# A change to a kernel

A Trainium2 kernel in Tile for eight cores. Each change is traced through the code before it is run; then its result is given, and at the end why.

## The inputs

From the reference program:

~~~python
kernel_name = 'mk_sandwich_d1_jaxref_r8_02f88b'
~~~

The reference program's inputs, by name, type and shape, before any split over the cores:

~~~text
L0_attn_x: bfloat16 [8, 512, 128]
L0_attn_W_in: bfloat16 [128, 128]
L0_attn_W_router: bfloat16 [4, 128]
L0_attn_W_kv: bfloat16 [256, 128]
L0_attn_W_beta: bfloat16 [128, 128]
L0_attn_b_beta: bfloat16 [4, 32]
L0_attn_W_q: bfloat16 [32, 128]
L0_attn_W_out: bfloat16 [128, 32]
L0_ffn_w1_w: bfloat16 [512, 128]
L0_ffn_w1_s: bfloat16 [512]
L0_ffn_w2_w: bfloat16 [512, 128]
L0_ffn_w2_s: bfloat16 [512]
L0_ffn_h1_w: bfloat16 [512, 512]
L0_ffn_h1_s: bfloat16 [512]
L0_ffn_h2_w: bfloat16 [512, 512]
L0_ffn_h2_s: bfloat16 [512]
L0_ffn_w3_w: bfloat16 [128, 512]
L0_ffn_w3_s: bfloat16 [128]
~~~

## The kernel

This version passes the check below.

~~~python
import numpy as np
import concourse.bass as bass
from concourse import mybir
from contextlib import ExitStack
dt = mybir.dt
A = mybir.AluOpType
F = mybir.ActivationFunctionType
AX = mybir.AxisListType.X
T = 512
NB = 4
NS = 32
WS = [96, 96, 96, 104, 120]
WO = [0, 96, 192, 288, 392]
NW = len(WS)
WM = max(WS)
G = 4
PC = 24
HD = 12
f32, f16, bf16 = dt.float32, dt.float16, dt.bfloat16
def input_shard_spec():
    return {"L0_attn_x": (("core_a", "core_b", "hbm"), None, None)}
def kernel(tc, ins, outs):
    nc = tc.nc
    x_in = ins["L0_attn_x"]
    g = lambda k: ins[k][:]
    V, S, PE, GP, SP = nc.vector, nc.scalar, nc.tensor, nc.gpsimd, nc.sync
    with ExitStack() as es:
        cst = es.enter_context(tc.sbuf_pool(name="cst", bufs=1))
        big = es.enter_context(tc.sbuf_pool(name="big", bufs=1))
        dram = es.enter_context(tc.tile_pool(name="dram", bufs=1, space=bass.MemoryType.DRAM))
        sps = es.enter_context(tc.psum_pool(name="sps", bufs=1))
        mps = es.enter_context(tc.psum_pool(name="mps", bufs=2))
        hps = es.enter_context(tc.psum_pool(name="hps", bufs=1))
        rps = [sps.tile([128, 512], f32, name=f"ps{k}")[:, 0:NS] for k in range(1)]
        def bank(dtype=f32, name="bank"):
            return mps.tile([128, 2048 // (4 if dtype == f32 else 2)], dtype, name=name, bufs=3 if name == "bank" else 2)
        def pbank(dtype=f32):
            return bank(dtype, "pbank")
        xs = big.tile([128, 4, 128], bf16, name="xs")
        xsrc = x_in[0].rearrange("(c p) d -> p c d", p=128)
        SP.dma_start(out=xs[:, 0], in_=xsrc[:, 0])
        misc = np.zeros((128, 128 + 120 + 122 + 1 + 16), np.float32)
        misc[:, 0:128] = np.eye(128)
        misc[:120, 128:248] = np.arange(120)[:, None] <= np.arange(120)[None, :]
        misc[:, 248:370] = np.arange(122)[None, :]
        misc[:, 370] = np.arange(128)
        misc[:, 371:387] = (np.arange(4)[None, :] < np.arange(4)[:, None]).reshape(1, 16)
        miscd = nc.inline_tensor(np.ascontiguousarray(misc))
        miscf = cst.tile([128, 387], f32, name="miscf")
        SP.dma_start(out=miscf[:, 0:128], in_=miscd[:, 0:128])
        GP.dma_start(out=miscf[:, 128:387], in_=miscd[:, 128:387])
        ident = miscf[:, 0:128]
        iotap = miscf[:, 370:371]
        trimask = miscf[:, 371:387]
        m16 = cst.tile([128, 370], f16, name="m16")
        ident16 = m16[:, 0:128]
        tri16 = m16[:, 128:248]
        iota0 = m16[:, 248:370]
        identb = cst.tile([128, 128], bf16, name="identb")
        V.tensor_copy(identb[:], ident)
        Mt = [big.tile([128, WM // 2, 2, 128], f16, name=f"M{h}") for h in range(2)]
        hist = big.tile([128, WM + 1, NS], f16, name="hist")
        histT = big.tile([128, 128, NS], f16, name="histT")
        Slast = big.tile([128, NS], f16, name="Slast")
        xres = big.tile([WM, NW, 128], bf16, name="xres")
        woT = big.tile([128, 128], f32, name="woT")
        w1s = big.tile([128, 1, 512], bf16, name="w1s")
        w2s = big.tile([128, 1, 512], bf16, name="w2s")
        h1s = big.tile([128, 4, 512], bf16, name="h1s")
        h2s = big.tile([128, 4, 512], bf16, name="h2s")
        w3s = big.tile([128, 4, 128], bf16, name="w3s")
        s3b = big.tile([128, 128], bf16, name="s3b")
        wkvT = big.tile([128, NB, 64], bf16, name="wkvT")
        wbT = big.tile([128, 128], bf16, name="wbT")
        bb = big.tile([128, 128], bf16, name="bb")
        qtok = big.tile([WM, NW, NS], f32, name="qtok")
        smh = big.tile([WM, NW, NB], f32, name="smh")
        act = big.tile([WM, NW, NB], f16, name="act")
        uw16 = big.tile([WM, NW, NB], f16, name="uw16")
        xtok = big.tile([WM, NW, 128], f16, name="xtok")
        mine = big.tile([WM, NW, 128], bf16, name="mine")
        halfm = big.tile([128, 4], f32, name="halfm")
        neghalf = big.tile([128, 4], f32, name="neghalf")
        V.memset(halfm[:], 0.5)
        V.memset(neghalf[:], -0.5)
        warm = big.tile([128, 1], f32, name="warm")
        GP.tensor_tensor(warm[:], halfm[:, 0:1], halfm[:, 0:1], op=A.pow)
        scrA = [dram.tile([NB, W, 2, NS], f16, name=f"scrA{w}") for w, W in enumerate(WS)]
        scrB = [dram.tile([NB, W, 2, NS], f16, name=f"scrB{w}") for w, W in enumerate(WS)]
        hd = [dram.tile([128, 128, NS], f16, name=f"hd{k}") for k in range(2)]
        sv = {}
        def rsqrt(pool, var, P, n, nm, eps=1e-5):
            v = pool.tile([128, n], f32, name=nm + "v")
            r = pool.tile([128, n], f32, name=nm + "r")
            V.tensor_scalar(v[0:P], var, eps, None, op0=A.add)
            sv["pow"] = GP.tensor_tensor(r[0:P], v[0:P], neghalf[0:P, 0:n], op=A.pow)
            return r
        wk = es.enter_context(tc.sbuf_pool(name="wk", bufs=2))
        wk1 = es.enter_context(tc.sbuf_pool(name="wk1", bufs=1))
        rot = {
            nm: [wk1.tile([128, NS], f16, name=f"{nm}{k}") for k in range(4)] for nm in ("U", "dZ", "th", "ct")
        }
        pst = es.enter_context(tc.sbuf_pool(name="pst", bufs=1))
        es2 = es.enter_context(ExitStack())
        stp = es2.enter_context(tc.sbuf_pool(name="stp", bufs=2))
        pes = es.enter_context(ExitStack())
        pro = pes.enter_context(tc.sbuf_pool(name="pro", bufs=1))
        wnat = pro.tile([128, 5, 128], bf16, name="wnat")
        S.dma_start(out=wnat[:, 0], in_=g("L0_attn_W_in")[:, :])
        SP.dma_start(out=wnat[0:32, 4], in_=g("L0_attn_W_q")[:, :])
        SP.dma_start(out=wnat[32:36, 4], in_=g("L0_attn_W_router")[:, :])
        S.dma_start(out=wnat[:, 1:3], in_=g("L0_attn_W_kv").rearrange("(a p) d -> p a d", p=128))
        S.dma_start(out=wnat[:, 3], in_=g("L0_attn_W_beta")[:, :])
        SP.dma_start(out=xs[:, 1:4], in_=xsrc[:, 1:4])
        S.dma_start(out=bb[:], in_=g("L0_attn_b_beta").rearrange("n i -> (n i)").partition_broadcast(128))
        wout = pro.tile([128, 32], bf16, name="wout")
        SP.dma_start(out=wout[:], in_=g("L0_attn_W_out")[:, :])
        st = pro.tile([128, 4, 6], f32, name="st")
        mv = pro.tile([128, 4, 2], f32, name="mv")
        xh = pro.tile([128, 4, 128], f32, name="xh")
        xhT = pro.tile([128, 512], f32, name="xhT")
        th0 = xh[:].rearrange("p c d -> p (c d)")
        xp = pro.tile([128, 560], f32, name="xp")
        winT = pro.tile([128, 128], f32, name="winT")
        wrq = pro.tile([128, 36], f32, name="wrq")
        lg = pro.tile([WM, NW, 4], f32, name="lg")
        mx = pro.tile([WM, NW], f32, name="mx")
        sm = pro.tile([WM, NW, 4], f32, name="sm")
        sms = pro.tile([WM, NW], f32, name="sms")
        cmp = pro.tile([WM, NW, 4, 4], f32, name="cmp")
        eq = pro.tile([WM, NW, 4, 4], f32, name="eq")
        rk = pro.tile([WM, NW, 4], f32, name="rk")
        uw = pro.tile([WM, NW, 4], f32, name="uw")
        def project(c0, c1, nm):
            for c in range(c0, c1):
                V.bn_stats(st[:, c], xs[:, c])
                V.bn_aggr(mv[:, c], st[:, c])
            rstd = rsqrt(pro, mv[:, c0:c1, 1], 128, c1 - c0, nm)
            pxt = bank()
            for c in range(c0, c1):
                V.tensor_scalar(
                    xh[:, c], xs[:, c], mv[:, c, 0:1], rstd[:, c - c0 : c - c0 + 1], op0=A.subtract, op1=A.mult
                )
                PE.transpose(pxt[:, c * 128 : (c + 1) * 128], xh[:, c], ident)
            r = slice(c0 * 128, c1 * 128)
            S.copy(xhT[:, r], pxt[:, r])
            pxp = bank()
            PE.matmul(pxp[:, r], winT[:], xhT[:, r], start=True, stop=True)
            S.activation(th0[:, r], pxp[:, r], F.Tanh, scale=0.5)
            V.scalar_tensor_tensor(xp[:, r], th0[:, r], 1.0, pxp[:, r], op0=A.add, op1=A.mult)
        def route(w0, w1):
            n_ = w1 - w0
            ws = slice(w0, w1)
            plq = bank()
            for w in range(w0, w1):
                PE.matmul(
                    plq[0:WM, w * 36 : w * 36 + 36], xp[:, WO[w] : WO[w] + WM], wrq[:], start=True, stop=True
                )
            lq = plq[0:WM, w0 * 36 : w1 * 36].rearrange("p (w c) -> p w c", c=36)
            V.tensor_copy(lg[:, ws], lq[:, :, 32:36])
            S.copy(qtok[:, ws], lq[:, :, 0:32])
            B4 = [WM, n_, 4]
            V.tensor_reduce(mx[:, ws], lg[:, ws], axis=AX, op=A.max)
            V.tensor_tensor(sm[:, ws], lg[:, ws], mx[:, ws].unsqueeze(2).to_broadcast(B4), op=A.subtract)
            S.activation(sm[:, ws], sm[:, ws], F.Exp)
            lgm = lg[:, ws].unsqueeze(2).to_broadcast([WM, n_, 4, 4])
            lgn = lg[:, ws].unsqueeze(3).to_broadcast([WM, n_, 4, 4])
            V.tensor_tensor(cmp[:, ws], lgm, lgn, op=A.is_gt)
            V.tensor_tensor(eq[:, ws], lgm, lgn, op=A.is_equal)
            eqf = eq[:, ws].rearrange("p c n m -> p c (n m)")
            V.tensor_tensor(eqf, eqf, trimask[0:WM].unsqueeze(1).to_broadcast([WM, n_, 16]), op=A.mult)
            V.tensor_tensor(cmp[:, ws], cmp[:, ws], eq[:, ws], op=A.add)
            V.tensor_reduce(rk[:, ws], cmp[:, ws], axis=AX, op=A.add)
            V.tensor_scalar(act[:, ws], rk[:, ws], 1.5, None, op0=A.is_lt)
            V.tensor_reduce(sms[:, ws], sm[:, ws], axis=AX, op=A.add)
            V.reciprocal(sms[:, ws], sms[:, ws])
            V.tensor_tensor(sm[:, ws], sm[:, ws], sms[:, ws].unsqueeze(2).to_broadcast(B4), op=A.mult)
            V.tensor_tensor(uw[:, ws], sm[:, ws], act[:, ws], op=A.mult)
            V.tensor_reduce(sms[:, ws], uw[:, ws], axis=AX, op=A.add)
            V.tensor_scalar(sms[:, ws], sms[:, ws], 1e-8, None, op0=A.add)
            V.reciprocal(sms[:, ws], sms[:, ws])
            V.tensor_tensor(uw16[:, ws], uw[:, ws], sms[:, ws].unsqueeze(2).to_broadcast(B4), op=A.mult)
            V.tensor_scalar(smh[:, ws], sm[:, ws], 0.5, None, op0=A.mult)
        def tokens(w):
            pxk = bank()
            PE.transpose(pxk[0:WM, 0:128], xp[:, WO[w] : WO[w] + WM], ident)
            S.copy(xtok[:, w], pxk[0:WM, 0:128])
        pwt = bank(bf16)
        PE.transpose(pwt[:, 0:128], wnat[:, 0], identb[:])
        PE.transpose(pwt[:, 128:164], wnat[0:36, 4], identb[0:36, 0:36])
        V.tensor_copy(winT[:], pwt[:, 0:128])
        V.tensor_scalar(wrq[:], pwt[:, 128:164], 0.5, None, op0=A.mult)
        V.tensor_copy(m16[:], miscf[:, 0:370])
        project(0, 1, "rx0")
        with tc.issue_after(sv["pow"].ins):
            for a in range(0, WM // 2, 12):
                GP.memset(Mt[0][:, a : a + 12].rearrange("p a b c -> p (a b c)").bitcast(f32), 0.0)
        tokens(0)
        route(0, 1)
        pwu = pbank(bf16)
        for a in range(3):
            PE.transpose(pwu[:, a * 128 : (a + 1) * 128], wnat[:, 1 + a], identb[:])
        V.tensor_scalar(wkvT[:].rearrange("p n k -> p (n k)"), pwu[:, 0:256], 0.5, None, op0=A.mult)
        V.tensor_scalar(wbT[:], pwu[:, 256:384], 0.5, None, op0=A.mult)
        def rest():
            V.memset(xp[:, 512:560], 0.0)
            project(1, 4, "rx1")
            for w in range(1, NW):
                tokens(w)
            route(1, NW)
            S.activation(warm[0:WM], sm[:, NW - 1, 0:1], F.Gelu)
            wo4 = pro.tile([128, 4, 32], bf16, name="wo4")
            V.tensor_copy(wo4[:], wout[:].unsqueeze(1).to_broadcast([128, 4, 32]))
            pwo = bank(bf16)
            PE.transpose(pwo[:, 0:128], wo4[:].rearrange("p a b -> p (a b)"), identb[:])
            V.tensor_copy(woT[:], pwo[:, 0:128])
        V.memset(Slast[:], 0.0)
        win = {}
        def prep(w):
            W = WS[w]
            WG = W + 1
            d = {}
            win[w] = d
            pcb = pbank()
            pc = pcb[:, 480:484]
            PE.matmul(pc[0:W], tri16[0:W, 0:W], act[0:W, w], start=True, stop=True)
            for n in range(4):
                PE.matmul(
                    pcb[:, n * W : (n + 1) * W],
                    act[0:W, w, n : n + 1].to_broadcast([W, 128]),
                    tri16[0:W, 0:W],
                    start=True,
                    stop=True,
                )
            yield
            posA = wk.tile([WM, 4], f32, name="posA")
            V.tensor_tensor(posA[0:W], pc[0:W], act[0:W, w], op=A.mult)
            pcv = pcb[:, 0 : 4 * W].rearrange("p (n t) -> p n t", n=4)
            cm = wk.tile([1, 1], f32, name="cm")
            ci = wk.tile([1, 1], dt.int32, name="ci")
            V.tensor_reduce(cm[:], pcv[0:1, :, W - 1], axis=AX, op=A.max)
            Gm = wk1.tile([WM, 4, WM + 2], f16, name="Gm")
            yield
            d["ci"] = ci
            V.tensor_copy(ci[:], cm[:])
            pos = wk.tile([128, 4 * WM], f16, name="pos", bufs=1)
            S.copy(pos[:, 0 : 4 * W], pcb[:, 0 : 4 * W])
            for n in range(4):
                V.tensor_scalar(
                    Gm[0:W, n, 0:WG], iota0[0:W, 0:WG], posA[0:W, n : n + 1], None, op0=A.is_equal
                )
                yield
            px = pbank()
            for n in range(4):
                PE.matmul(px[:, n * W : n * W + W], xtok[0:W, w], Gm[0:W, n, 1:WG], start=True, stop=True)
            pw = px[:, 480:488].rearrange("p (z n) -> p z n", z=2)
            for n in range(4):
                for z in range(2):
                    PE.matmul(
                        pw[0:W, z, n : n + 1],
                        Gm[0:W, n, 1 - z : 1 - z + W],
                        uw16[0:W, w, n : n + 1],
                        start=True,
                        stop=True,
                    )
            yield
            xc = wk1.tile([128, 4 * WM], f16, name="xc")
            S.copy(xc[:, 0 : 2 * W], px[:, 0 : 2 * W])
            oh = wk.tile([128, 4, WM], f16, name="oh", bufs=3)
            d["oh"] = oh
            yield
            S.copy(xc[:, 2 * W : 4 * W], px[:, 2 * W : 4 * W])
            wc = wk.tile([WM, 2, 4], f32, name="wc")
            V.tensor_copy(wc[0:W], pw[0:W])
            yield
            xcn = lambda n: xc[:, n * W : n * W + W]
            pk = pbank()
            for n in range(4):
                PE.matmul(pk[0:W, n * 64 : n * 64 + 64], xcn(n), wkvT[:, n], start=True, stop=True)
            for n in range(4):
                PE.matmul(
                    pk[0:W, 256 + n * 32 : 288 + n * 32],
                    xcn(n),
                    wbT[:, n * 32 : n * 32 + 32],
                    start=True,
                    stop=True,
                )
            wb = wk1.tile([WM, 2, 4, 32], f32, name="wb")
            V.tensor_copy(
                wb[0:W].rearrange("p z n i -> p (z n) i"),
                wc[0:W].rearrange("p z n -> p (z n)").unsqueeze(2).to_broadcast([W, 8, 32]),
            )
            yield
            kv = pk[0:W, 0:256].rearrange("p (n k j) -> p n k j", n=4, k=2)
            ksq = wk1.tile([WM, 4, 32], f32, name="ksq")
            S.activation(ksq[0:W], kv[:, :, 0], F.Square)
            yield
            ss = wk.tile([WM, 4], f32, name="ss")
            V.tensor_reduce(ss[0:W], ksq[0:W], axis=AX, op=A.add)
            nrm = wk.tile([WM, 4], f32, name="nrm")
            GP.tensor_tensor(nrm[0:W], ss[0:W], halfm[0:W], op=A.pow)
            yield
            zb = wk1.tile([WM, 128], f32, name="zb")
            V.tensor_tensor(zb[0:W], pk[0:W, 256:384], bb[0:W], op=A.add)
            yield
            tA = wk1.tile([WM, 4, 2, 32], f16, name="tA")
            tB = wk1.tile([WM, 4, 2, 32], f16, name="tB")
            S.activation(zb[0:W], zb[0:W], F.Tanh, scale=0.5)
            yield
            z4 = zb[0:W].rearrange("p (n i) -> p n i", n=4)
            V.tensor_scalar(zb[0:W], zb[0:W], 0.5, 0.5, op0=A.mult, op1=A.add)
            S.mul(tB[0:W, :, 0], kv[:, :, 1], -1.0)
            yield
            V.tensor_tensor(tA[0:W, :, 0], z4, wb[0:W, 1], op=A.mult)
            yield
            V.tensor_tensor(tA[0:W, :, 1], z4, tA[0:W, :, 0], op=A.subtract)
            SP.dma_start(
                out=scrA[w][:].rearrange("n p q i -> p n (q i)"), in_=tA[0:W].rearrange("p n q i -> p n (q i)")
            )
            yield
            V.tensor_scalar(nrm[0:W], nrm[0:W], 1e-6, None, op0=A.add)
            yield
            V.reciprocal(nrm[0:W], nrm[0:W])
            yield
            kn = wk.tile([WM, 4, 32], f16, name="kn")
            sv["kn"] = V.tensor_tensor(
                kn[0:W], kv[:, :, 0], nrm[0:W].unsqueeze(2).to_broadcast([W, 4, 32]), op=A.mult
            )
            yield
            (V.tensor_copy if w == 0 else S.copy)(tB[0:W, :, 1], kn[0:W])
            SP.dma_start(
                out=scrB[w][:].rearrange("n p q i -> p n (q i)"), in_=tB[0:W].rearrange("p n q i -> p n (q i)")
            )
            ptk = pbank(f16)
            PE.transpose(ptk[:, 0:W], kn[0:W].rearrange("p n i -> p (n i)"), ident16[0:W, 0:W])
            ptw = pbank()
            PE.transpose(ptw[:, 0:W], wb[0:W, 0].rearrange("p n i -> p (n i)"), ident[0:W, 0:W])
            yield
            kncol = wk.tile([128, WM], f16, name="kncol")
            wkcol = wk.tile([128, WM], f16, name="wkcol")
            okcol = wk.tile([128, WM], f16, name="okcol")
            wcol = wk.tile([128, WM], f32, name="wcol")
            omw = wk.tile([128, WM], f32, name="omw")
            S.mul(kncol[:, 0:W], ptk[:, 0:W], -1.0)
            S.copy(wcol[:, 0:W], ptw[:, 0:W])
            yield
            V.memset(wkcol[:, 0:1], 0.0)
            V.tensor_tensor(wkcol[:, 1:W], kncol[:, 1:W], wcol[:, 0 : W - 1], op=A.mult)
            GP.tensor_tensor(okcol[:, 0:W], kncol[:, 0:W], wkcol[:, 0:W], op=A.subtract)
            GP.tensor_scalar(omw[:, 0:W], wcol[:, 0:W], -1.0, 1.0, op0=A.mult, op1=A.add)
            d.update(kncol=kncol, wkcol=wkcol, okcol=okcol, wcol=wcol, omw=omw)
            d["bcb"] = wk.tile([128, WM, 2, NS], f16, name="bcb")
            d["KV"] = wk.tile([128, WM, NS], f16, name="KV")
            d["mc"] = {}
            d["ready"] = True
            yield
            for n in range(4):
                V.tensor_scalar(oh[:, n, 0:W], pos[:, n * W : n * W + W], iotap, None, op0=A.is_equal)
                yield
        def fetchb(w, a, b):
            SP.dma_start(
                out=win[w]["bcb"][:, a:b].rearrange("p t q i -> p (t q i)"),
                in_=scrA[w][:, a:b].rearrange("n t q i -> n (t q i)").unsqueeze(1).to_broadcast([4, 32, (b - a) * 64]),
            )
        def fetch(w, a, b):
            d = win[w]
            H = WS[w] // 2
            half = int(a >= H)
            if ("stg", half) not in d:
                d["stg", half] = stp.tile([128, WM // 2, 2, NS], f16, name="stg")
            SP.dma_start(
                out=d["stg", half][:, a - half * H : b - half * H].rearrange("p t q i -> p (t q i)"),
                in_=scrB[w][:, a:b].rearrange("n t q i -> n (t q i)").unsqueeze(1).to_broadcast([4, 32, (b - a) * 64]),
            )
        def build(w, a, b):
            d = win[w]
            L = b - a
            H = WS[w] // 2
            half = int(a >= H)
            stg = d["stg", half][:, a - half * H : b - half * H]
            mc = stp.tile([128, PC, 2, NS], f16, name="mc")
            d["mc"][a] = mc
            h = (L + 1) // 2
            for lo, hi in ((0, h), (h, L)):
                cb = lambda c: c[:, a + lo : a + hi].unsqueeze(2).to_broadcast([128, hi - lo, NS])
                GP.tensor_tensor(d["KV"][:, a + lo : a + hi], stg[:, lo:hi, 0], cb(d["kncol"]), op=A.mult)
                yield
                GP.tensor_tensor(mc[:, lo:hi, 1], stg[:, lo:hi, 1], cb(d["wkcol"]), op=A.mult)
                yield from idle(2)
                GP.tensor_tensor(mc[:, lo:hi, 0], stg[:, lo:hi, 1], cb(d["okcol"]), op=A.mult)
                yield from idle(2)
        def build0(b):
            d = win[0]
            stg = d["stg", 0]
            V.tensor_tensor(
                d["KV"][:, 0:b], stg[:, 0:b, 0], d["kncol"][:, 0:b].unsqueeze(2).to_broadcast([128, b, NS]), op=A.mult
            )
            for E, z, c in ((V, 0, "okcol"), (GP, 1, "wkcol")):
                for n in range(4):
                    sl = slice(32 * n, 32 * n + 32)
                    E.tensor_tensor(
                        Mt[0][sl, 0:b, z, sl],
                        stg[sl, 0:b, 1],
                        d[c][sl, 0:b].unsqueeze(2).to_broadcast([32, b, NS]),
                        op=A.mult,
                    )
        def idle(n):
            for _ in range(n):
                yield
        def spread(w, a, b):
            H = WS[w] // 2
            h = 0 if a < H else 1
            mc = win[w]["mc"][a]
            for n in range(4):
                sl = slice(32 * n, 32 * n + 32)
                SP.dma_start(out=Mt[h][sl, a - h * H : b - h * H, :, sl], in_=mc[sl, 0 : b - a])
        def pieces(w, half):
            W = WS[w]
            lo, hi = (0, W // 2) if half == 0 else (W // 2, W)
            return [(a, min(a + PC, hi)) for a in range(lo, hi, PC)]
        def step(w, s, last):
            d = win[w]
            W = WS[w]
            H = W // 2
            M = Mt[0][:, s] if s < H else Mt[1][:, s - H]
            bcb = d["bcb"]
            prev = sv["S1"]
            pt = rps[0]
            U, dZ, th, ct = (rot[nm][s % 4][:] for nm in ("U", "dZ", "th", "ct"))
            PE.matmul(pt, ident16, d["KV"][:, s], start=True, stop=False)
            if s == 0:
                dZ0 = rot["dZ"][3][:]
                V.tensor_tensor(dZ0, prev, bcb[:, 0, 1], op=A.mult)
                PE.matmul(pt, M[:, 0], prev, start=False, stop=False)
                PE.matmul(pt, ident16, dZ0, start=False, stop=True)
            else:
                PE.matmul(pt, M[:, 0], sv["S2"], start=False, stop=False)
                PE.matmul(pt, ident16, sv["dZ"], start=False, stop=False)
                PE.matmul(pt, M[:, 1], sv["th"], start=False, stop=False)
                PE.matmul(pt, ident16, sv["ct"], start=False, stop=True)
            if s < W - 1:
                V.tensor_tensor(dZ, prev, bcb[:, s + 1, 1], op=A.mult)
            S.activation(th, pt, F.Tanh)
            S.activation(U, prev, F.Copy, scale=d["omw"][:, s : s + 1])
            if s < W - 1:
                V.tensor_tensor(ct, th, bcb[:, s + 1, 0], op=A.mult)
            if s == 0:
                S.copy(hist[:, 0], prev)
            dst = hist[:, s + 1]
            V.scalar_tensor_tensor(dst, th, d["wcol"][:, s : s + 1], U, op0=A.mult, op1=A.add)
            if last:
                V.scalar_tensor_tensor(Slast[:], th, d["wcol"][:, s : s + 1], U, op0=A.mult, op1=A.add)
            sv.update(S2=prev, S1=dst, th=th, dZ=dZ, ct=ct)
        def flush(w, a, b):
            SP.dma_start(out=hd[w % 2][a:b].rearrange("q p i -> p q i"), in_=hist[:, a:b])
        def stats(src, P):
            st_ = wk.tile([128, 6], f32, name="lnst")
            mv_ = wk.tile([128, 2], f32, name="lnmv")
            V.bn_stats(st_[0:P], src)
            yield
            V.bn_aggr(mv_[0:P], st_[0:P])
            yield
            return mv_[0:P, 0:1], rsqrt(wk, mv_[0:P, 1:2], P, 1, "ln")[0:P]
        def layernorm(src, dst, P):
            mean, r_ = yield from stats(src, P)
            yield from idle(2)
            V.tensor_scalar(dst, src, mean, r_, op0=A.subtract, op1=A.mult)
        def layernorm_add(src, dst, P, add):
            mean, r_ = yield from stats(src, P)
            yc = wk1.tile([WM, 128], f32, name="yc")
            V.tensor_scalar(yc[0:P], src, mean, None, op0=A.subtract)
            yield from idle(2)
            V.scalar_tensor_tensor(dst, yc[0:P], r_, add, op0=A.mult, op1=A.add)
        def hload(w, a, b):
            SP.dma_start(out=histT[a:b], in_=hd[w % 2][a:b])
        def prods(P):
            return [pst.tile([128, NS // 2, NB, NS], f16, name=f"prod{k}")[0:P] for k in range(2)]
        def readout(w, sq):
            W = WS[w]
            oh = win[w]["oh"]
            prod = prods(WM)
            hf = histT[0 : W + 1].rearrange("p (n j) i -> p n j i", n=4)
            def gather(ph, j0, half):
                for n in (0, 1) if half == 0 else (2, 3):
                    PE.matmul(
                        ph[0:W, :, n], oh[0 : W + 1, n, 0:W], hf[:, n, j0 : j0 + 4], start=True, stop=True
                    )
            def newph():
                return hps.tile([128, 4, NB, NS], f32, name="ph", bufs=2)
            def accum(q):
                PE.matmul(
                    sq[0:W],
                    ident16[0:W, 0:W],
                    prod[(q % 8) // 4][0:W, q // 8 * 4 + q % 4].rearrange("p n i -> p (n i)"),
                    start=(q == 0),
                    stop=(q == 31),
                )
            pa = newph()
            gather(pa, 0, 0)
            gather(pa, 0, 1)
            yield
            for j0 in range(0, 32, 8):
                pb = newph()
                for q in range(6):
                    if q < 2:
                        gather(pb, j0 + 4, q)
                    elif q > 3 and j0 < 24:
                        if q == 4:
                            pa = newph()
                        gather(pa, j0 + 8, q - 4)
                    if 0 < q < 5:
                        accum(j0 + q - 1)
                    if q > 2:
                        accum(j0 + q + 1)
                    if q == 0 and j0:
                        accum(j0 - 1)
                    if q < 4:
                        j = j0 + q
                        V.tensor_scalar(
                            prod[0][0:W, j0 // 2 + q], pa[0:W, q], qtok[0:W, w, j : j + 1], None, op0=A.mult
                        )
                    if q > 1:
                        j = j0 + 2 + q
                        S.activation(
                            prod[1][0:W, j0 // 2 + q - 2], pb[0:W, q - 2], F.Copy, scale=qtok[0:W, w, j : j + 1]
                        )
                    yield
            accum(31)
            yield
        def readout_last(w, sq):
            W = WS[w]
            oh = win[w]["oh"]
            prod = prods(WM)
            hi = histT[0 : W + 1].rearrange("p x i -> p (x i)").rearrange("p (i x) -> p i x", i=NS)
            for a in range(4):
                pt = (pbank if a < 2 else bank)(f16)
                for b in range(8):
                    PE.transpose(pt[0 : W + 1, b * 128 : b * 128 + 128], hist[:, 0 : W + 1, a * 8 + b], ident16)
                (S.copy if a % 2 else V.tensor_copy)(
                    hi[:, a * 8 : a * 8 + 8].rearrange("p i x -> p (i x)"), pt[0 : W + 1]
                )
            hf = hi.rearrange("p i (n j) -> p n j i", n=4)
            for q in range(8):
                ph = hps.tile([128, 4, NB, NS], f32, name="ph", bufs=2) if q % 2 else pbank().rearrange(
                    "p (j n i) -> p j n i", j=4, n=NB
                )
                for n in range(4):
                    PE.matmul(
                        ph[0:W, :, n], oh[0 : W + 1, n, 0:W], hf[:, n, q * 4 : q * 4 + 4], start=True, stop=True
                    )
                pr = prod[q // 4][0:W, q % 4 * 4 : q % 4 * 4 + 4]
                qs = qtok[0:W, w, q * 4 : q * 4 + 4]
                if q in (1, 4, 6):
                    for j in range(4):
                        S.activation(pr[:, j], ph[0:W, j], F.Copy, scale=qs[:, j : j + 1])
                else:
                    V.tensor_tensor(
                        pr.rearrange("p j n i -> p j (n i)"),
                        ph[0:W].rearrange("p j n i -> p j (n i)"),
                        qs.unsqueeze(2).to_broadcast([W, 4, 128]),
                        op=A.mult,
                    )
                for j in range(4):
                    PE.matmul(
                        sq[0:W],
                        ident16[0:W, 0:W],
                        pr[:, j].rearrange("p n i -> p (n i)"),
                        start=(q == 0 and j == 0),
                        stop=(q == 7 and j == 3),
                    )
            yield
        def post(w):
            W = WS[w]
            sq = bank()[:, 0:128]
            yield from (readout if w + 1 < NW else readout_last)(w, sq)
            sg = wk1.tile([WM, 128], f32, name="sg")
            s2 = wk1.tile([WM, 128], f32, name="s2")
            S.activation(s2[0:W], sq[0:W], F.Square)
            s2v = s2[0:W].rearrange("p (n i) -> p n i", n=4)
            yield
            V.tensor_tensor(s2v, s2v, smh[0:W, w].unsqueeze(2).to_broadcast([W, 4, 32]), op=A.mult)
            S.activation(sg[0:W], sq[0:W], F.Tanh, scale=0.5)
            yield
            V.scalar_tensor_tensor(sg[0:W], sg[0:W], 1.0, s2[0:W], op0=A.add, op1=A.mult)
            yield
            po = bank()
            PE.transpose(po[:, 0:W], sg[0:W], ident[0:W, 0:W])
            oT = wk1.tile([128, WM], f32, name="oT")
            S.copy(oT[:, 0:W], po[:, 0:W])
            yield
            py = bank()
            PE.matmul(py[0:W, 0:128], oT[:, 0:W], woT[:], start=True, stop=True)
            yield
            x1 = wk.tile([WM, 128], f32, name="x1")
            yield from layernorm_add(py[0:W, 0:128], x1[0:W], W, xres[0:W, w])
            yield
            xh2 = wk.tile([WM, 128], f16, name="xh2")
            yield from layernorm(x1[0:W], xh2[0:W], W)
            yield
            pz = bank(f16)
            PE.transpose(pz[:, 0:W], xh2[0:W], ident16[0:W, 0:W])
            z = wk.tile([128, WM], f16, name="z")
            S.copy(z[:, 0:W], pz[:, 0:W])
            yield
            p1, p2 = bank(), bank()
            sl_ = wk1.tile([128, 4 * WM], f32, name="sl_")
            ha = wk.tile([128, 4 * WM], f16, name="ha")
            rr = [slice(m * W, (m + 1) * W) for m in range(4)]
            hh = [slice(0, 2 * W), slice(2 * W, 4 * W)]
            for m in range(4):
                PE.matmul(p1[:, rr[m]], w1s[:, 0, m * 128 : (m + 1) * 128], z[:, 0:W], start=True, stop=True)
            yield
            for m in range(4):
                PE.matmul(p2[:, rr[m]], w2s[:, 0, m * 128 : (m + 1) * 128], z[:, 0:W], start=True, stop=True)
            S.activation(sl_[:, hh[0]], p1[:, hh[0]], F.Tanh, scale=0.5)
            yield
            S.activation(sl_[:, hh[1]], p1[:, hh[1]], F.Tanh, scale=0.5)
            yield
            for r in hh:
                V.scalar_tensor_tensor(sl_[:, r], sl_[:, r], 1.0, p1[:, r], op0=A.add, op1=A.mult)
                yield
            for r in hh:
                V.tensor_tensor(ha[:, r], sl_[:, r], p2[:, r], op=A.mult)
                yield
            for wt in (h1s, h2s):
                hb = wk.tile([128, 4 * WM], f16, name="hb")
                pab = (bank(), bank())
                def mm(m, kk):
                    PE.matmul(
                        pab[m // 2][:, rr[m % 2]],
                        wt[:, kk, m * 128 : (m + 1) * 128],
                        ha[:, rr[kk]],
                        start=(kk == 0),
                        stop=(kk == 3),
                    )
                for m in range(4):
                    for kk in range(4):
                        mm(m, kk)
                    if m == 2:
                        S.activation(hb[:, hh[0]], pab[0][:, hh[0]], F.Gelu)
                    yield
                S.activation(hb[:, hh[1]], pab[1][:, hh[0]], F.Gelu)
                yield
                ha = hb
            pf = bank()
            for kk in range(4):
                PE.matmul(
                    pf[0:W, 0:128], ha[:, kk * W : (kk + 1) * W], w3s[:, kk], start=(kk == 0), stop=(kk == 3)
                )
            yield
            yield from layernorm_add(pf[0:W, 0:128], mine[0:W, w], W, x1[0:W])
        def ffn_weights():
            for nm, t_ in (("w1", w1s), ("w2", w2s), ("h1", h1s), ("h2", h2s), ("w3", w3s)):
                SP.dma_start_transpose(out=t_[:], in_=g(f"L0_ffn_{nm}_w")[:, :])
        def scales_load():
            sc = prods(128)[0].rearrange("p a b c -> p (a b c)").bitcast(bf16).rearrange("p (k o) -> p k o", k=4)
            for k, nm in enumerate(("w1", "w2", "h1", "h2")):
                SP.dma_start(out=sc[:, k], in_=g(f"L0_ffn_{nm}_s").partition_broadcast(128))
            SP.dma_start(out=s3b[:], in_=g("L0_ffn_w3_s").partition_broadcast(128))
            return sc
        def ffn_scales_gp():
            GP.tensor_scalar(sc[:, 1], sc[:, 1], 0.5, None, op0=A.mult)
            yield
            for k, t_ in enumerate((w1s, w2s)):
                for hf in range(2):
                    r = slice(hf * 256, hf * 256 + 256)
                    GP.tensor_tensor(t_[:, 0, r], t_[:, 0, r], sc[:, k, r], op=A.mult)
                    yield
            for q in range(4):
                GP.tensor_tensor(w3s[:, q], w3s[:, q], s3b[:], op=A.mult)
                yield
        def ffn_scales():
            for k, t_ in ((2, h1s), (3, h2s)):
                for kk in range(4):
                    for q in range(4):
                        r = slice(q * 128, q * 128 + 128)
                        V.tensor_tensor(t_[:, kk, r], t_[:, kk, r], sc[:, k, r], op=A.mult)
                        yield
        ffn_weights()
        sc = scales_load()
        posts = []
        V.memset(mine[:].rearrange("p w d -> p (w d)"), 0.0)
        def run(*gens):
            for g_ in gens:
                for _ in g_:
                    pass
        def loads(w):
            for p in pieces(w, 1):
                yield from build(w, *p)
                spread(w, *p)
            if w == 0:
                posts.append(ffn_scales())
                yield from ffn_scales_gp()
            while w + 1 < NW and not win.get(w + 1, {}).get("ready"):
                yield
            if w + 1 < NW:
                W1 = WS[w + 1]
                fetch(w + 1, 0, W1 // 2)
                fetchb(w + 1, 0, W1)
                yield from idle(5)
                for p in pieces(w + 1, 0):
                    yield from build(w + 1, *p)
                fetch(w + 1, W1 // 2, W1)
        run(prep(0))
        first = [(0, 8), (8, 24), (24, 48)]
        for p in first:
            fetch(0, *p)
            fetchb(0, *p)
        build0(8)
        for p in first[1:]:
            run(build(0, *p))
            spread(0, *p)
        fetch(0, 48, 96)
        fetchb(0, 48, 96)
        with tc.issue_after(sv["kn"].ins):
            rest()
            GP.memset(hist[:], 0.0)
            for a in range(0, WM // 2, 12):
                GP.memset(Mt[1][:, a : a + 12].rearrange("p a b c -> p (a b c)").bitcast(f32), 0.0)
        for w in range(NW):
            SP.dma_start(out=xres[0 : WS[w], w], in_=x_in[0, WO[w] : WO[w] + WS[w]])
        pes.close()
        ET = mybir.EngineType
        ms = es.enter_context(ExitStack())
        ms.enter_context(tc.manual_schedule(engines={ET.PE, ET.Activation, ET.DVE, ET.SP, ET.Pool}))
        sv.update(S1=Slast[:])
        for w in range(NW):
            W = WS[w]
            H = W // 2
            ld = loads(w)
            pr = prep(w + 1) if w + 1 < NW else iter(())
            for s in range(H):
                if s == H - 1:
                    run(pr, ld)
                step(w, s, s == H - 1)
                if s % 8 == 7 and w + 1 < NW:
                    flush(w, s - 7, s + 1)
                next(ld, None)
                slots = 2 - int(next(pr, 0) is None)
                ready = posts if s >= HD else posts[:-1]
                for g_ in list(ready[:slots]):
                    if next(g_, 0) is not None:
                        posts.remove(g_)
                if s == H - 6:
                    cnt = nc.values_load(win[w]["ci"][0:1, 0:1], min_val=0, max_val=W)
            if w + 1 < NW:
                flush(w, H - H % 8, H + 1)
                hload(w, 0, H + 1)
                for p in pieces(w + 1, 0):
                    spread(w + 1, *p)
            with ExitStack() as nest:
                for s0 in range(H, W, G):
                    nest.enter_context(tc.If(cnt > s0))
                    for s in range(s0, s0 + G):
                        step(w, s, s == s0 + G - 1)
            sv.update(S1=Slast[:], S2=None)
            if w + 1 < NW:
                flush(w, H + 1, W + 1)
                hload(w, H + 1, W + 1)
                posts.append(post(w))
        def share(w0, w1, nm):
            every = evp.tile([WM, 8, w1 - w0, 128], bf16, name=nm)
            with tc.collective(replica_groups=[list(range(8))], shared_outs=[every[:]], sems=1) as cc:
                (recv,) = cc.sems
                cc.remote_dma_broadcast_einops(
                    every[:].rearrange("p r w d -> p r (w d)"),
                    mine[:, w0:w1].rearrange("p w d -> p (w d)"),
                    remote_sem=recv,
                    repeat="R p f -> S p R f",
                )
                cc.wait_inc(recv, 16, acquire=[every[:]])
            for w in range(w0, w1):
                (SP if w % 2 else S).dma_start(
                    out=outs[0][:, WO[w] : WO[w] + WS[w]].rearrange("b p d -> p b d"),
                    in_=every[0 : WS[w], :, w - w0],
                )
        ms.close()
        es2.close()
        evp = es.enter_context(tc.sbuf_pool(name="evp", bufs=1))
        run(*posts)
        share(0, NW - 1, "every0")
        run(post(NW - 1))
        share(NW - 1, NW, "every1")
~~~

## The check

Each version is built for the chip and then run in the instruction-level simulator with its race detector on. The run must end, and the outputs must be finite and agree with the reference within bounds. A version can fail by a data race, a semaphore race, a deadlock, NaN or inf, wrong values, a read of memory that it has not written, or a refusal by the build. The simulator fills memory that was never written with NaN and refuses most reads of bytes that still belong to an earlier tile. Tile gives a tile its slot at its first write; tiles of one tag take their slots in the order in which the code first writes them, while other ready work may be reordered; a deadlock over slots is found when the kernel is built.

## Change 1, to the kernel above

~~~diff
--- before.py
+++ after.py
@@ -451,6 +451,8 @@
             if last:
                 V.scalar_tensor_tensor(Slast[:], th, d["wcol"][:, s : s + 1], U, op0=A.mult, op1=A.add)
             sv.update(S2=prev, S1=dst, th=th, dZ=dZ, ct=ct)
+        def hbank():
+            return hps.tile([128, 4, NB, NS], f32, name="ph", bufs=2)[:].rearrange("p j n i -> p (j n i)")
         def flush(w, a, b):
             SP.dma_start(out=hd[w % 2][a:b].rearrange("q p i -> p q i"), in_=hist[:, a:b])
         def stats(src, P):
@@ -467,7 +469,7 @@
             V.tensor_scalar(dst, src, mean, r_, op0=A.subtract, op1=A.mult)
         def layernorm_add(src, dst, P, add):
             mean, r_ = yield from stats(src, P)
-            yc = wk1.tile([WM, 128], f32, name="yc")
+            yc = wk.tile([WM, 128], f32, name="yc")
             V.tensor_scalar(yc[0:P], src, mean, None, op0=A.subtract)
             yield from idle(2)
             V.scalar_tensor_tensor(dst, yc[0:P], r_, add, op0=A.mult, op1=A.add)
@@ -533,21 +535,26 @@
             prod = prods(WM)
             hi = histT[0 : W + 1].rearrange("p x i -> p (x i)").rearrange("p (i x) -> p i x", i=NS)
             for a in range(4):
-                pt = (pbank if a < 2 else bank)(f16)
+                pt = pbank(f16) if a % 2 else hbank().bitcast(f16)
                 for b in range(8):
                     PE.transpose(pt[0 : W + 1, b * 128 : b * 128 + 128], hist[:, 0 : W + 1, a * 8 + b], ident16)
                 (S.copy if a % 2 else V.tensor_copy)(
                     hi[:, a * 8 : a * 8 + 8].rearrange("p i x -> p (i x)"), pt[0 : W + 1]
                 )
+                yield
             hf = hi.rearrange("p i (n j) -> p n j i", n=4)
-            for q in range(8):
-                ph = hps.tile([128, 4, NB, NS], f32, name="ph", bufs=2) if q % 2 else pbank().rearrange(
-                    "p (j n i) -> p j n i", j=4, n=NB
-                )
+            phs = []
+            def gather(q):
+                ph = (pbank() if q % 2 else hbank()).rearrange("p (j n i) -> p j n i", j=4, n=NB)
+                phs.append(ph)
                 for n in range(4):
                     PE.matmul(
                         ph[0:W, :, n], oh[0 : W + 1, n, 0:W], hf[:, n, q * 4 : q * 4 + 4], start=True, stop=True
                     )
+            for q in range(3):
+                gather(q)
+            for q in range(8):
+                ph = phs[q]
                 pr = prod[q // 4][0:W, q % 4 * 4 : q % 4 * 4 + 4]
                 qs = qtok[0:W, w, q * 4 : q * 4 + 4]
                 if q in (1, 4, 6):
@@ -560,6 +567,8 @@
                         qs.unsqueeze(2).to_broadcast([W, 4, 128]),
                         op=A.mult,
                     )
+                if q + 3 < 8:
+                    gather(q + 3)
                 for j in range(4):
                     PE.matmul(
                         sq[0:W],
@@ -568,40 +577,8 @@
                         start=(q == 0 and j == 0),
                         stop=(q == 7 and j == 3),
                     )
-            yield
-        def post(w):
-            W = WS[w]
-            sq = bank()[:, 0:128]
-            yield from (readout if w + 1 < NW else readout_last)(w, sq)
-            sg = wk1.tile([WM, 128], f32, name="sg")
-            s2 = wk1.tile([WM, 128], f32, name="s2")
-            S.activation(s2[0:W], sq[0:W], F.Square)
-            s2v = s2[0:W].rearrange("p (n i) -> p n i", n=4)
-            yield
-            V.tensor_tensor(s2v, s2v, smh[0:W, w].unsqueeze(2).to_broadcast([W, 4, 32]), op=A.mult)
-            S.activation(sg[0:W], sq[0:W], F.Tanh, scale=0.5)
-            yield
-            V.scalar_tensor_tensor(sg[0:W], sg[0:W], 1.0, s2[0:W], op0=A.add, op1=A.mult)
-            yield
-            po = bank()
-            PE.transpose(po[:, 0:W], sg[0:W], ident[0:W, 0:W])
-            oT = wk1.tile([128, WM], f32, name="oT")
-            S.copy(oT[:, 0:W], po[:, 0:W])
-            yield
-            py = bank()
-            PE.matmul(py[0:W, 0:128], oT[:, 0:W], woT[:], start=True, stop=True)
-            yield
-            x1 = wk.tile([WM, 128], f32, name="x1")
-            yield from layernorm_add(py[0:W, 0:128], x1[0:W], W, xres[0:W, w])
-            yield
-            xh2 = wk.tile([WM, 128], f16, name="xh2")
-            yield from layernorm(x1[0:W], xh2[0:W], W)
-            yield
-            pz = bank(f16)
-            PE.transpose(pz[:, 0:W], xh2[0:W], ident16[0:W, 0:W])
-            z = wk.tile([128, WM], f16, name="z")
-            S.copy(z[:, 0:W], pz[:, 0:W])
-            yield
+                yield
+        def ffn(W, z):
             p1, p2 = bank(), bank()
             sl_ = wk1.tile([128, 4 * WM], f32, name="sl_")
             ha = wk.tile([128, 4 * WM], f16, name="ha")
@@ -642,6 +619,76 @@
                 S.activation(hb[:, hh[1]], pab[1][:, hh[0]], F.Gelu)
                 yield
                 ha = hb
+            return ha
+        def ffn_last(W, z):
+            sl_ = wk1.tile([128, 4 * WM], f32, name="sl_")
+            ha = wk.tile([128, 4 * WM], f16, name="ha")
+            rr = [slice(m * W, (m + 1) * W) for m in range(4)]
+            hh = [slice(0, 2 * W), slice(2 * W, 4 * W)]
+            p1 = (pbank(), pbank())
+            p2 = (hbank(), hbank())
+            for wt, pp in ((w1s, p1), (w2s, p2)):
+                for m in range(4):
+                    PE.matmul(
+                        pp[m // 2][:, rr[m % 2]], wt[:, 0, m * 128 : (m + 1) * 128], z[:, 0:W], start=True, stop=True
+                    )
+            for h in range(2):
+                S.activation(sl_[:, hh[h]], p1[h][:, hh[0]], F.Tanh, scale=0.5)
+                V.scalar_tensor_tensor(sl_[:, hh[h]], sl_[:, hh[h]], 1.0, p1[h][:, hh[0]], op0=A.add, op1=A.mult)
+                V.tensor_tensor(ha[:, hh[h]], sl_[:, hh[h]], p2[h][:, hh[0]], op=A.mult)
+            for wt in (h1s, h2s):
+                hb = wk.tile([128, 4 * WM], f16, name="hb")
+                pab = (bank(), bank()) if wt is h1s else (pbank(), pbank())
+                order = [(m, kk) for m in (0, 2) for kk in (0, 1)]
+                for m in range(4):
+                    order += [(m, kk) for kk in range(2 - m % 2 * 2, 4)]
+                for m, kk in order:
+                    PE.matmul(
+                        pab[m // 2][:, rr[m % 2]],
+                        wt[:, kk, m * 128 : (m + 1) * 128],
+                        ha[:, rr[kk]],
+                        start=(kk == 0),
+                        stop=(kk == 3),
+                    )
+                for h in range(2):
+                    S.activation(hb[:, hh[h]], pab[h][:, hh[0]], F.Gelu)
+                ha = hb
+            yield
+            return ha
+        def post(w):
+            W = WS[w]
+            sq = bank()[:, 0:128]
+            yield from (readout if w + 1 < NW else readout_last)(w, sq)
+            sg = wk1.tile([WM, 128], f32, name="sg")
+            s2 = wk1.tile([WM, 128], f32, name="s2")
+            S.activation(s2[0:W], sq[0:W], F.Square)
+            s2v = s2[0:W].rearrange("p (n i) -> p n i", n=4)
+            yield
+            V.tensor_tensor(s2v, s2v, smh[0:W, w].unsqueeze(2).to_broadcast([W, 4, 32]), op=A.mult)
+            S.activation(sg[0:W], sq[0:W], F.Tanh, scale=0.5)
+            yield
+            V.scalar_tensor_tensor(sg[0:W], sg[0:W], 1.0, s2[0:W], op0=A.add, op1=A.mult)
+            yield
+            po = bank()
+            PE.transpose(po[:, 0:W], sg[0:W], ident[0:W, 0:W])
+            oT = wk1.tile([128, WM], f32, name="oT")
+            S.copy(oT[:, 0:W], po[:, 0:W])
+            yield
+            py = bank()
+            PE.matmul(py[0:W, 0:128], oT[:, 0:W], woT[:], start=True, stop=True)
+            yield
+            x1 = wk.tile([WM, 128], f32, name="x1")
+            yield from layernorm_add(py[0:W, 0:128], x1[0:W], W, xres[0:W, w])
+            yield
+            xh2 = wk.tile([WM, 128], f16, name="xh2")
+            yield from layernorm(x1[0:W], xh2[0:W], W)
+            yield
+            pz = bank(f16)
+            PE.transpose(pz[:, 0:W], xh2[0:W], ident16[0:W, 0:W])
+            z = wk.tile([128, WM], f16, name="z")
+            S.copy(z[:, 0:W], pz[:, 0:W])
+            yield
+            ha = yield from (ffn if w + 1 < NW else ffn_last)(W, z)
             pf = bank()
             for kk in range(4):
                 PE.matmul(
@@ -758,6 +805,8 @@
                 flush(w, H + 1, W + 1)
                 hload(w, H + 1, W + 1)
                 posts.append(post(w))
+        es2.close()
+        evp = es.enter_context(tc.sbuf_pool(name="evp", bufs=1))
         def share(w0, w1, nm):
             every = evp.tile([WM, 8, w1 - w0, 128], bf16, name=nm)
             with tc.collective(replica_groups=[list(range(8))], shared_outs=[every[:]], sems=1) as cc:
@@ -770,14 +819,17 @@
                 )
                 cc.wait_inc(recv, 16, acquire=[every[:]])
             for w in range(w0, w1):
-                (SP if w % 2 else S).dma_start(
+                SP.dma_start(
                     out=outs[0][:, WO[w] : WO[w] + WS[w]].rearrange("b p d -> p b d"),
                     in_=every[0 : WS[w], :, w - w0],
                 )
+        tail = post(NW - 1)
+        for _ in range(4):
+            next(tail)
+        for g_ in posts:
+            for _ in g_:
+                next(tail, None)
+        share(0, NW - 1, "every0")
+        run(tail)
+        share(NW - 1, NW, "every1")
         ms.close()
-        es2.close()
-        evp = es.enter_context(tc.sbuf_pool(name="evp", bufs=1))
-        run(*posts)
-        share(0, NW - 1, "every0")
-        run(post(NW - 1))
-        share(NW - 1, NW, "every1")
~~~

### Trace

1. The diff in order.
- New `hbank()`: a tag "ph" tile (bufs=2, pool `hps`) viewed as [128, 512].
- `yc`: from `wk1` (1 slot) to `wk` (2 slots).
- `readout_last`: transposes alternate `hbank` and `pbank`, with a yield per `a`. Gathers go through `phs`, three ahead, with a yield per `q`.
- `ffn` is split out of `post`. New `ffn_last` uses `pbank`, `hbank` and `bank`, and a reordered h1/h2 matmul list.
- `es2.close()` and `evp` move before `share`. Output DMAs all go on SP. The tail now interleaves with `posts` and sits inside `manual_schedule`; `ms.close()` comes last.

2. PSUM total. `sps` 1, "bank" 3, "pbank" 2, "ph" 2 make 8 banks of 2 KiB. `hbank` reuses tag "ph" at the same shape, so the sum stays 8. `hbank().bitcast(f16)` gives [128, 1024] f16. For b=7 the transpose writes columns 896:1024, inside the bank.

3. Where is `post(3)` when the tail starts? `pr` for w=4 is `iter(())`, so `next(pr, 0)` is 0, `0 is None` is false and slots = 2. Yields in `post` for w<4: readout 1+24+1 = 26, s2/sm/sg 29, po 30, py 31, `layernorm_add` 35, then 36, `layernorm` 40, 41, z 42, ffn 43 to 59, pf 60, `layernorm_add` 64. Earlier windows (H 48, 48, 48, 52; prep has 27 yields and leaves one slot meanwhile) leave `post(2)` near 25 at the start of w=4. It gets 12 more for s<12 and finishes near s=37. `post(3)` advances at s=12..59, 48 times, so it stands at yield 48. The second `ha` half, h1, h2 and pf are still to come.

4. First four `next(tail)`: a=0 "ph", a=1 "pbank", a=2 "ph", a=3 "pbank". Does `histT` still serve `post(3)`? Its gathers were all emitted before yield 26, so the write to `hi` is an ordinary tracked write after read. The "ph" tiles of that readout have also had their last readers emitted. `hist` is read after the nested `If` blocks, and its unused entries carry the early memset.

5. Tail call 5 emits gathers 0 (ph), 1 (pbank), 2 (ph). At q=0 the product reads ph0, then gather(3) takes the second pbank. At q=1 `S.activation` reads ph1, then gather(4) needs a "ph" slot; ph0's only reader precedes it. At q=4, gather(7) needs a pbank after tile 5: tile 3 was read at q=3, tile 5 stays live, so one slot is free. At q=5, `q + 3 < 8` fails and no gather is made. No in-order PE instruction waits for a reader written later.

6. `accum` over `sq`: q=0, j=0 has start and q=7, j=3 has stop. The gathers interleaved with it write other banks, so `first_mm`, which the Trainium skill's PSUM page says clears a whole bank × quadrant, does not touch the open sum.

7. Do three "bank" slots suffice while both generators run? `post(3)` call k is followed by tail call k-44. Call 49 reads p2 for the last time; tail 5 then opens `sq`. Calls 50 to 54 hold two `pab` banks plus `sq`: three. At call 55 both old `pab` banks have had their Gelu (52 and 54), so the new pair fits. `sq` is last read at tail 14 (call 58). Call 60 opens pf; tail 16 opens po, whose copy follows at once. Tail 17 opens py while pf stays live until 63. The peak is three.

8. Is the count sensitive? Holding `sq` beside another post's two-bank ffn already occurs in window 4, so a shift by a few calls keeps two `pab` and `sq`, or pf, po and py.

9. `yc`: call 63 writes it for `post(3)`, call 65 reads it, and tail 20 writes its own between them. One slot would make DVE wait on its own later instruction; `wk.tile` with bufs=2 closes this. lnst, lnmv, lnv and lnr have two slots, one live per generator. `sg`, `s2` and `oT` have one slot, but `post(3)` finished them by call 31. `sl_` was last read at 49, and the tail writes it only in `ffn_last`. `prod` of `post(3)` was finished at yield 26. `x1` of `post(3)` is read at 65, and the tail's takes the second slot.

10. `ffn_last`: p1 takes both pbanks and p2 both "ph"; all gathers were read. W=120, so `rr[1]` ends at column 240 of 512. `p1[h][:, hh[0]]` covers columns 0:240, matching m=2h and 2h+1.

11. Order for h1: (0,0) (0,1) (2,0) (2,1), then m=0: `range(2, 4)`; m=1: `range(0, 4)`; m=2: 2, 3; m=3: 0..3. Each pair appears once, 16 in all. Could m=1's start clear an open m=0? Both are in `pab[0]`, but (0,3) stops before (1,0). m=2 is open meanwhile in `pab[1]`, a different bank, and stops before (3,0). h2 uses the pbanks, whose p1 readers precede.

12. SBUF space: `yc` nets +512 B. Summed: cst about 2,560, big 96,200, wk 60,928, wk1 9,456, pst 8,192, stp 21,504, pro about 9,750, total about 208,590 of about 212,800. Rounding small tiles to 32 B adds under 1 KiB, so it fits. `evp` needs 8,192+2,048 in place of stp's 21,504.

13. Pool order: `pes` is closed, so `stp` is the top SBUF pool when `es2.close()` runs. Its readers (builds, spreads) are all emitted. `evp` is read only through `every0` and `every1`.

14. Collectives in program order: `share(0, 4)` comes after `post(3)`'s last `mine` write (call 65). The tail still owes `rsqrt` on Pool, which may queue behind the receive wait, but no peer's first broadcast depends on that later work. All eight cores run the same order. SP holds only output DMAs afterwards, and the tail needs none. How `tc.collective` behaves inside `manual_schedule` is not in the printed lines.

15. Weighing: slots, accumulation groups, indices and space all close. The riskiest new access is the interleaved tail beside `post(3)`, closed by `yc = wk.tile(...)` and by the three-bank peak. The remaining doubt is the collective and pool opening inside the manual schedule. The forecast is a pass.

Verdict before the run: it passes the check (chance of passing: 77 in 100).

### Result

The version passed the check.

## Why change 1 passed

A near version deadlocked:

~~~text
concourse.bass_interp.DeadlockException: Deadlock detected!
Tile yc_7564 (needed by I-7565, InstTensorScalarPtr from kernel.py::473) is waiting for a slot of tag 'yc' (without tag= or offset=, a tile's tag is its name) of pool 'wk1' (bufs=1); all of that tag's slots are held by yc_7557.
If the tiles on a line above must be live at the same time, raise bufs= for their tag or give some of them another tag.
Core 0, ins I-7566, InstTensorScalarPtr from kernel.py::475 deadlocked waiting for instruction I-7565, InstTensorScalarPtr from kernel.py::473 to start in instruction I-7566
[cut]
~~~

From that version to this one:

~~~diff
--- before.py
+++ after.py
@@ -470,5 +470,5 @@
         def layernorm_add(src, dst, P, add):
             mean, r_ = yield from stats(src, P)
-            yc = wk1.tile([WM, 128], f32, name="yc")
+            yc = wk.tile([WM, 128], f32, name="yc")
             V.tensor_scalar(yc[0:P], src, mean, None, op0=A.subtract)
             yield from idle(2)
@@ -640,14 +640,15 @@
                 hb = wk.tile([128, 4 * WM], f16, name="hb")
                 pab = (bank(), bank()) if wt is h1s else (pbank(), pbank())
-                for h in range(2):
-                    for m in range(4):
-                        for kk in (2 * h, 2 * h + 1):
-                            PE.matmul(
-                                pab[m // 2][:, rr[m % 2]],
-                                wt[:, kk, m * 128 : (m + 1) * 128],
-                                ha[:, rr[kk]],
-                                start=(kk == 0),
-                                stop=(kk == 3),
-                            )
+                order = [(m, kk) for m in (0, 2) for kk in (0, 1)]
+                for m in range(4):
+                    order += [(m, kk) for kk in range(2 - m % 2 * 2, 4)]
+                for m, kk in order:
+                    PE.matmul(
+                        pab[m // 2][:, rr[m % 2]],
+                        wt[:, kk, m * 128 : (m + 1) * 128],
+                        ha[:, rr[kk]],
+                        start=(kk == 0),
+                        stop=(kk == 3),
+                    )
                 for h in range(2):
                     S.activation(hb[:, hh[h]], pab[h][:, hh[0]], F.Gelu)
~~~

The weakest place is the tail interleaved with the last of `posts`, because `ms.close()` now comes last and DVE runs in code order. `post(3)` writes `yc` in its call 63 and reads it in call 65. `next(tail, None)` makes the tail's own `yc` write in its call 20, paired with call 64, so two tiles are live. `yc = wk.tile(...)`, bufs=2, gives each a slot.

The near version had `wk1.tile`, bufs=1. Its message says that yc_7564, needed by I-7565, waits while yc_7557 holds the slot, and that I-7566 waits for I-7565 to start. I-7566, at the reading line, is likely `post(3)`'s `scalar_tensor_tensor`, the last reader of yc_7557, queued behind the tail's write. The rule comes from the message: tiles live together need that many slots. Before the change, `run(*posts)` ended before `run(post(NW - 1))`, which protected one slot.

The near version's matmul loop held a second fault (not run). It issued (0,0), (0,1), then (1,0) with start in the same bank. By the Trainium skill's PSUM page that clears m=0's bits, so (0,2) would overwrite its partial sum. The new `order` finishes m=0 before m=1 starts.

On a chip. No chip run of this version is shown, and a pass in the simulator leaves that open.

The trace in hindsight. The forecast was right. Step 9 decided it: calls 63 and 65, with tail call 20 between, recount exactly and match the adjacent ids in the near run. Step 11 closed the accumulation order.

Step 3, "finishes near s=37": `post(2)` has made 37 calls when s=12 begins and needs 28 more, so it ends at s=39. `post(3)` still gets 48 calls.

Step 14, "may queue behind the receive wait": the default `cc.wait_inc` executes nothing and holds no engine. Later accesses of `every` wait.

The three-bank peak of step 7 and the byte total of step 12 recount. The pass settles step 14's doubt about the collective inside the manual schedule, which rested on unprinted behaviour, for the build and simulator only.

To carry over. When two generators that ran one after the other are interleaved under a fixed engine order, pair their calls and count, for every shared tag, the tiles live between first write and last access. Where matmul groups that each begin with start share a bank and quadrant, check that each group stops before the next one starts.
